# A change to a kernel

A Trainium2 kernel in raw Bass. Each change is traced through the code before it is run; then its result is given, and at the end why.

## The inputs

From the reference program:

~~~python
kernel_name = 'mk_lm_tower_d1_tok_ids1024_r4_59b096'
~~~

The reference program's inputs, by name, type and shape:

~~~text
x: int32 [16, 256]
L0_tok_W: float32 [256, 50257]
L0_attn_w_qkv: float32 [6, 256, 768]
L0_attn_w_out: float32 [6, 256, 256]
L0_attn_b_out: float32 [6, 256]
L0_attn_gamma: float32 [6, 256]
L0_attn_beta: float32 [6, 256]
L0_ffn_gate_w: float32 [256, 8]
L0_ffn_ew1: float32 [8, 256, 512]
L0_ffn_ew2: float32 [8, 256, 512]
L0_ffn_ew3: float32 [8, 512, 256]
L0_ffn_sw1: float32 [256, 512]
L0_ffn_sw2: float32 [256, 512]
L0_ffn_sw3: float32 [512, 256]
~~~

## The kernel

This version passes the check below. Parts that the changes do not touch are left out, as marked.

~~~python
from contextlib import ExitStack
import numpy as np
import concourse.bass as bass
from concourse import mybir
P = 128
def tower(nc, x_ids, tok_w, w_qkv, w_out, b_out, gamma, beta, gate_w, ew1, ew2, ew3, sw1, sw2, sw3, out):
    f32, f16, i32 = mybir.dt.float32, mybir.dt.float16, mybir.dt.int32
    ALU = mybir.AluOpType
    ACT = mybir.ActivationFunctionType
    AX = mybir.AxisListType
    NB, SEQ = x_ids.shape
    D, VOCAB = tok_w.shape
    DEPTH = w_qkv.shape[0]
    E, _, HID = ew1.shape
    TOK = NB * SEQ
    NT = TOK // P
    TB = SEQ // P
    KH = D // P
    HC = HID // P
    NE = E + 1
    ITEMS = DEPTH * NB
    EPS = 1e-5
    TOPK = 2
    W2 = 2 * P
    SHP = TOK // W2
    PAIRS = (TOK * TOPK + E * (W2 - 1)) // W2
    SLOT_TILES = 2 * PAIRS
    RING = 2
    ROUND = 6
    ROUNDS = -(-PAIRS // ROUND)
    WORDS = ROUNDS * ROUND
    assert SHP % 2 == 0 and (PAIRS - 1) % ROUND >= 1 and E ** (ROUND + 1) <= 1 << 24
    WS = 64.0
    KS = 4096.0
    PS = 256.0
    VCH = 512
    VBUF = 4
    VSTEP = VCH * VBUF
    VBLK = VCH // P
    STRETCH = 7
    VROWS = STRETCH * VSTEP
    NSTRETCH = -(-VOCAB // VROWS)
    def first_column(eng, step, j):
        v, last = step * VSTEP + j * VCH, VOCAB - VCH
        return eng.snap(v - (v > last) * (v - last)).with_bounds(min_val=0, max_val=last, guaranteed_mod_val=0, out_of_modulus=1)
    emb_rows = nc.dram_tensor("emb_rows", (VROWS, D), f32, kind="Internal").ap()
    x_rows = nc.dram_tensor("x_rows", (TOK + W2, 2 * D), f16, kind="Internal").ap()
    acc_rows = nc.dram_tensor("acc_rows", (TOK + W2, D), f32, kind="Internal").ap()
    slot_rows = nc.dram_tensor("slot_rows", (P * SLOT_TILES, 2), i32, kind="Internal").ap()
    h0_rows = nc.dram_tensor("h0_rows", (TOK, D), f32, kind="Internal").ap()
    def wait(eng, sem, value):
        if not (isinstance(value, int) and value <= 0):
            eng.wait_ge(sem, value)
    ctx = ExitStack()
    with ctx:
        def sb(name, shape, dt, where=ctx):
            return where.enter_context(nc.sbuf_tensor(name, shape, dt))
        def sem(name):
            return ctx.enter_context(nc.semaphore(name))
        X = sb("X", [P, NT, D], f32)
        W12h = sb("W12h", [P, NE, KH, 2 * HID], f16)
        W12l = sb("W12l", [P, NE, KH, 2 * HID], f16)
        W3h = sb("W3h", [P, NE, HC, D], f16)
        W3l = sb("W3l", [P, NE, HC, D], f16)
        ident = sb("ident", [P, P], f32)
        ident16 = sb("ident16", [P, P], f16)
        before = sb("before", [P, P], f16)
        ones16 = sb("ones16", [P, P], f16)
        idx = sb("idx", [P, NT], i32)
        epst = sb("epst", [P, TB], f32)
        mhalf = sb("mhalf", [P, NT], f32)
        stats = sb("stats", [P, 8, 6], f32)
        mv = sb("mv", [P, NT, 2], f32)
        rstd = sb("rstd", [P, NT], f32)
        h0b = sb("h0b", [P, 2, 4, D], f32)
        pb = [ctx.enter_context(nc.psum_tensor(f"bank{i}", [P, 512], f32)) for i in range(8)]
        s_ids = sem("s_ids")
        s_idrow = sem("s_idrow")
        s_const = sem("s_const")
        s_wload = [sem(f"s_wload{i}") for i in range(VBUF)]
        s_wtr = [sem(f"s_wtr{i}") for i in range(VBUF)]
        s_wcp = [sem(f"s_wcp{i}") for i in range(VBUF)]
        s_wst = [sem(f"s_wst{i}") for i in range(VBUF)]
        s_fstage = [sem(f"s_fstage{i}") for i in range(2)]
        s_fhi, s_flo = sem("s_fhi"), sem("s_flo")
        s_gath = [sem(f"s_gath{i}") for i in range(4)]
        s_h0st = [sem(f"s_h0st{i}") for i in range(4)]
        s_reuse, s_passed, s_passed_sp = sem("s_reuse"), sem("s_passed"), sem("s_passed_sp")
        s_id, s_idmax, s_wstage, s_gap = sem("s_id"), sem("s_idmax"), sem("s_wstage"), sem("s_gap")
        s_st, s_stat, s_var, s_rstd, s_norm = sem("s_st"), sem("s_stat"), sem("s_var"), sem("s_rstd"), sem("s_norm")
        NG4 = NT // 4
        emb = ExitStack()
        VW = [sb(f"VW{i}", [P, KH, VCH], f32, emb) for i in range(VBUF)]
        VR = [sb(f"VR{i}", [P, VBLK, D], f32, emb) for i in range(VBUF)]
        FST = [sb(f"FST{i}", [P, KH * 2 * HID + HC * D], f32, emb) for i in range(2)]
        idrow = W3l[0:1, :, :, :].rearrange("p e c n -> p (e c n)").bitcast(i32)[:, 0:TOK]
        idmax = sb("idmax", [1, 1], i32, emb)
        emb.close()
        FW12 = KH * 2 * HID
        att = ExitStack()
        WQKV = KH * 3 * D
        WL = WQKV + KH * D
        Wst = sb("Wst", [P, WL], f32, att)
        WSL = NB // 2
        WSN = WL // WSL
        Wsc = sb("Wsc", [P, WSN], f32, att)
        Wn = sb("Wn", [P, 2, WL], f16, att)
        Wc = sb("Wc", [P, 2, WL], f16, att)
        rows = sb("rows", [P, 2, 3, D], f32, att)
        xn = h0b[:, 0, 0:TB, :]
        amv = [sb(f"amv{i}", [P, TB, 2], f32, att) for i in range(2)]
        avar = sb("avar", [P, TB], f32, att)
        arstd = [sb(f"arstd{i}", [P, TB], f32, att) for i in range(2)]
        hf = h0b[:, 0, TB:2 * TB, :]
        hhl = [sb(f"hhl{i}", [P, 2, TB, D], f16, att) for i in range(2)]
        hT = [sb(f"hT{i}", [P, 2, TB, KH, P], f16, att) for i in range(2)]
        EQhl = sb("EQhl", [P, 2, KH, SEQ], f16, att)
        eqT = [sb(f"eqT{i}", [P, 2, KH, TB, P], f16, att) for i in range(2)]
        khl = sb("khl", [P, 2, TB, D], f16, att)
        vT = [sb(f"vT{i}", [P, 2, KH, SEQ], f16, att) for i in range(2)]
        MT = sb("MT", [P, 2, KH, D], f16, att)
        PR = sb("PR", [P, 2, KH, D], f16, att)
        qmax, nqmax, zq = (sb(n, [P, KH], f32, att) for n in ("qmax", "nqmax", "zq"))
        rzq = [sb(f"rzq{i}", [P, KH], f32, att) for i in range(2)]
        kmax, nkmax, zk, zks, rzks = (sb(n, [P, TB], f32, att) for n in ("kmax", "nkmax", "zk", "zks", "rzks"))
        att.close()
        s_rows = sem("s_rows")
        s_wsc, s_wnhi, s_wnlo = sem("s_wsc"), sem("s_wnhi"), sem("s_wnlo")
        s_wq, s_wk, s_wv, s_wo = sem("s_wq"), sem("s_wk"), sem("s_wv"), sem("s_wo")
        s_astat, s_amv, s_avar, s_arstd, s_xn = (sem(n) for n in ("s_astat", "s_amv", "s_avar", "s_arstd", "s_xn"))
        s_hg, s_hf, s_h, s_xb = (sem(n) for n in ("s_hg", "s_hf", "s_h", "s_xb"))
        s_hT = [sem(f"s_hT{i}") for i in range(2)]
        s_eqT = [sem(f"s_eqT{i}") for i in range(2)]
        s_q, s_qmax, s_nqmax, s_eq, s_eqhi, s_eqlo, s_rzq = (
            sem(n) for n in ("s_q", "s_qmax", "s_nqmax", "s_eq", "s_eqhi", "s_eqlo", "s_rzq"))
        s_k, s_kmax, s_nkmax, s_ek, s_zks, s_rzks, s_khi, s_klo = (
            sem(n) for n in ("s_k", "s_kmax", "s_nkmax", "s_ek", "s_zks", "s_rzks", "s_khi", "s_klo"))
        s_v, s_vhi, s_vlo = sem("s_v"), sem("s_vhi"), sem("s_vlo")
        s_m, s_mhi, s_mlo = sem("s_m"), sem("s_mhi"), sem("s_mlo")
        s_p, s_phi, s_plo = sem("s_p"), sem("s_phi"), sem("s_plo")
        s_o, s_x = sem("s_o"), sem("s_x")
        b_h, b_q, b_k, b_v, b_e, b_m, b_p, b_o = pb
        EQ = b_h[:, :].rearrange("p (k n) -> p k n", k=KH)
        EK = b_e[:, :].rearrange("p (k n) -> p k n", k=TB)
        q_ps = b_q[:, :].rearrange("p (k n) -> p k n", k=KH)
        k_ps = b_k[:, :].rearrange("p (k n) -> p k n", k=TB)
        v_ps = b_v[:, :].rearrange("p (k n) -> p k n", k=KH)
        m_ps = b_m[:, :].rearrange("p (k n) -> p k n", k=KH)
        p_ps = b_p[:, :].rearrange("p (k n) -> p k n", k=KH)
        o_ps = b_o[:, :].rearrange("p (k n) -> p k n", k=TB)
        ffn = ExitStack()
# ... lines 152 to 208 left out
        def stretches(eng):
            eng.wait_ge(s_idmax, 1)
            return eng.snap(eng.value_load(idmax[0:1, 0:1], min_val=0, max_val=VOCAB - 1) // VROWS + 1)
        def steps(eng):
            return eng.snap(stretches(eng) * STRETCH)
        def layer(u):
            return u // NB
        def seq(u):
            return u % NB
        def tiles(u):
            return X[:, bass.ds(seq(u) * TB, TB), :]
        def wview(w, part, j, k, c0, n):
            at = k * 3 * D + j * D + c0 if j < 3 else WQKV + k * D + c0
            return w[:, part, at:at + n]
        PARTS = [(0, 0), (0, 1), (1, 0)]
        AHEAD = 6
        def item_loop(eng, one, lead, prepare=False):
            def pair(h, prep):
                for p in range(2):
                    one(eng.snap(h * 2 + p), p, prep)
            for t in range(-lead, 2):
                one(t, t % 2, prepare and t >= 0)
            if not prepare:
                with eng.Fori(1, (ITEMS - AHEAD) // 2) as h:
                    pair(h, False)
            else:
                with eng.Fori(1, NB // 4) as h:
                    pair(h, True)
                with eng.Fori(NB // 4, NB // 2) as h:
                    pair(h, False)
                with eng.Fori(1, DEPTH - 1) as l:
                    with eng.Fori(0, NB // 4) as b:
                        pair(eng.snap(l * (NB // 2) + b), True)
                    with eng.Fori(NB // 4, NB // 2) as b:
                        pair(eng.snap(l * (NB // 2) + b), False)
                with eng.Fori((ITEMS - NB) // 2, (ITEMS - AHEAD) // 2) as h:
                    pair(h, False)
            for t in range(ITEMS - AHEAD, ITEMS):
                one(t, t % 2, False)
        def landed(u):
            return (u // 2 + 1) * 16
        EARLY = 2
        def have(u):
            return not isinstance(u, int) or 0 <= u < ITEMS
        @block.sync
        def _(sp):
# ... lines 255 to 257 left out
            def load_expert(e):
                if e >= 2:
                    sp.wait_ge(s_flo, e - 1)
                w1, w2, w3 = (ew1[e], ew2[e], ew3[e]) if e < E else (sw1, sw2, sw3)
                st = FST[e % 2]
                st12 = st[:, 0:FW12].rearrange("p (k w n) -> p k w n", k=KH, w=2)
                sp.dma_start(st12[:, :, 0, :], w1.rearrange("(k p) n -> p k n", p=P)).then_inc(s_fstage[e % 2], 16)
                sp.dma_start(st12[:, :, 1, :], w2.rearrange("(k p) n -> p k n", p=P)).then_inc(s_fstage[e % 2], 16)
                sp.dma_start(st[:, FW12:].rearrange("p (c n) -> p c n", c=HC),
                             w3.rearrange("(c p) n -> p c n", p=P)).then_inc(s_fstage[e % 2], 16)
            for e in range(EARLY):
                load_expert(e)
            src = tok_w.rearrange("(k p) v -> p k v", p=P)
            def load(step, v0, j):
                if not isinstance(step, int):
                    sp.wait_ge(s_wtr[j], step)
                sp.dma_start(VW[j][:, :, :], src[:, :, bass.ds(v0, VCH)]).then_inc(s_wload[j], 16)
            for j in range(VBUF):
                load(0, j * VCH, j)
            for e in range(EARLY, EARLY + 2):
                load_expert(e)
            n = steps(sp)
            with sp.Fori(1, n) as step:
                for j in range(VBUF):
                    load(step, first_column(sp, step, j), j)
            for e in range(EARLY + 2, NE):
                load_expert(e)
            for g in range(4):
                sp.wait_ge(s_gath[g], (n // STRETCH) * (16 * NT // 4))
                sp.dma_start(h0_rows.rearrange("(t p) d -> p t d", p=P)[:, g * NT // 4:(g + 1) * NT // 4, :],
                             X[:, g * NT // 4:(g + 1) * NT // 4, :]).then_inc(s_h0st[g], 16)
            sp.wait_ge(s_flo, NE)
            def stage(l):
                if l:
                    sp.wait_ge(s_wsc, WSL * l)
                sp.dma_start(Wst[:, 0:WQKV].rearrange("p (k n) -> p k n", k=KH),
                             w_qkv[l].rearrange("(k p) n -> p k n", p=P)).then_inc(s_wstage, 16)
                sp.dma_start(Wst[:, WQKV:].rearrange("p (k n) -> p k n", k=KH),
                             w_out[l].rearrange("(k p) n -> p k n", p=P)).then_inc(s_wstage, 16)
            def stage_rows(l):
                if l:
                    sp.wait_ge(s_xb, NB * (l - 1) + 1)
                for r, v in enumerate((gamma, beta, b_out)):
                    sp.dma_start(rows[:, l % 2, r, :], v[l:l + 1, :].broadcast_to([P, D])).then_inc(s_rows, 16)
            def install(l, j):
                used, ready = ((s_q, s_wq), (s_k, s_wk), (s_v, s_wv), (s_p, s_wo))[j]
                sp.wait_ge(s_wnlo, WSL * (l + 1))
                if l:
                    sp.wait_ge(used, NB * l)
                if j < 3:
                    part = lambda w, a: w[:, a, 0:WQKV].rearrange("p (k j n) -> p k j n", k=KH, j=3)[:, :, j, :]
                else:
                    part = lambda w, a: w[:, a, WQKV:]
                for a in range(2):
                    sp.dma_start(part(Wc, a), part(Wn, a)).then_inc(ready, 16)
            def turn_h(w, p):
                sp.wait_ge(s_h, w + 1)
                sp.sem_inc(s_passed_sp, 1)
                wait(sp, s_v, w - 1)
                sp.sem_inc(s_passed_sp, 1)
                sp.dma_start_transpose(hT[p][:, :, :, :, :].rearrange("p a t k n -> p (a t k) n"),
                                       hhl[p][:, :, :, :].rearrange("p a t d -> p (a t d)")).then_inc(s_hT[p], 16)
            def turn_eq(u, p):
                sp.wait_ge(s_eqlo, u + 1)
                sp.sem_inc(s_passed_sp, 1)
                wait(sp, s_m, u - 1)
                sp.sem_inc(s_passed_sp, 1)
                sp.dma_start_transpose(eqT[p][:, :, :, :, :].rearrange("p a k t n -> p (a k t) n"),
                                       EQhl[:, :, :, :].rearrange("p a k n -> p (a k n)")).then_inc(s_eqT[p], 16)
            def turns(t, p):
                if have(t + 4):
                    turn_h(t + 4 if isinstance(t, int) else sp.snap(t + 4), p)
                if have(t + 2):
                    turn_eq(t + 2 if isinstance(t, int) else sp.snap(t + 2), p)
            stage(0)
            stage_rows(0)
            for j in range(4):
                install(0, j)
            stage(1)
            stage_rows(1)
            turns(-4, 0)
            turns(-3, 1)
            for l in range(DEPTH):
                first = NB * l
                turns(first - 2, 0)
                if l:
                    install(l, 3)
                turns(first - 1, 1)
                with sp.Fori(first // 2, (first + NB) // 2 - 2) as h:
                    for p in range(2):
                        turns(sp.snap(h * 2 + p), p)
                turns(first + NB - 4, 0)
                if l + 1 < DEPTH:
                    for j in range(3):
                        install(l + 1, j)
                turns(first + NB - 3, 1)
                if l + 2 < DEPTH:
                    stage(l + 2)
                    stage_rows(l + 2)
            def load_h0(g):
                if g >= 2:
                    sp.wait_ge(s_h1, g - 1)
                sp.dma_start(h0b[:, g % 2, :, :], h0_rows.rearrange("(t p) d -> p t d", p=P)[:, 4 * g:4 * g + 4, :])\
                  .then_inc(s_h0ld[g % 2], 16)
            sp.wait_ge(s_h0st[3], 16)
            sp.wait_ge(s_h, ITEMS)
            load_h0(0)
            load_h0(1)
            sp.wait_ge(s_ffnc, 1)
            sp.dma_start(gw[:, :, :], gate_w.rearrange("(k p) e -> p k e", p=P)).then_inc(s_gw, 16)
            sp.dma_start(slot_rows.rearrange("(p t) c -> p (t c)", p=P), blank[:, :, :].rearrange("p t c -> p (t c)")).then_inc(s_blank, 16)
            for w in range(2):
                pad = slice(TOK + w * P, TOK + (w + 1) * P)
                sp.dma_start(acc_rows[pad, :], zrow[:, :]).then_inc(s_pad, 16)
                sp.dma_start(x_rows[pad, :], zrow[:, :].bitcast(f16)).then_inc(s_pad, 16)
            for g in range(NG4):
                if g + 2 < NG4:
                    load_h0(g + 2)
                sp.wait_ge(s_fxlo, g + 1)
                sp.dma_start(x_rows[g * 4 * P:(g + 1) * 4 * P, :].rearrange("(t p) d -> p t d", p=P),
                             xhl[:, g % 2, :, :, :].rearrange("p t a d -> p t (a d)")).then_inc(s_xst[g % 2], 16)
            sp.wait_ge(s_scat, 16 * TOPK * NT)
            sp.dma_start(slots[:, :, :].rearrange("p t c -> p (t c)"), slot_rows.rearrange("(p t) c -> p (t c)", p=P)).then_inc(s_slots, 16)
            for g in range(NG4):
                sp.wait_ge(s_acc, 2 * (g + 1))
                sp.dma_start(acc_rows[g * 4 * P:(g + 1) * 4 * P, :].rearrange("(t p) d -> p t d", p=P),
                             X[:, 4 * g:4 * g + 4, :]).then_inc(s_accinit, 16)
            sp.wait_ge(s_sadd, 32 * PAIRS)
            flat = out.rearrange("b s d -> (b s) d")
            for g in range(4):
                at = slice(g * TOK // 4, (g + 1) * TOK // 4)
                sp.dma_start(flat[at, :], acc_rows[at, :]).then_inc(s_out, 16)
            sp.wait_ge(s_out, 64)
        @block.gpsimd
        def _(pool):
# ... lines 393 to 404 left out
            pool.wait_ge(s_ids, 16)
            pool.sem_inc(s_reuse, 1)
            with pool.Fori(0, stretches(pool)) as q:
                for j in range(VBUF):
                    pool.wait_ge(s_wst[j], (q + 1) * (STRETCH * 16))
                pool.sem_inc(s_passed, 1)
                for t in range(NT):
                    pool.indirect_dma_start(out=X[:, t, :], out_offset=None, in_=emb_rows,
# ... lines 413 to 415 left out
                for g in range(4):
                    pool.wait_ge(s_gath[g], (q + 1) * 128)
                pool.sem_inc(s_passed, 1)
                pool.tensor_scalar(idx[:, :], idx[:, :], -VROWS, None, ALU.add).then_inc(s_reuse, 1)
                pool.wait_ge(s_reuse, q + 2)
                pool.sem_inc(s_passed, 1)
            def cut(n):
                lo = bass.ds((n % WSL) * WSN, WSN)
                pool.wait_ge(s_wnhi, n + 1)
                pool.sem_inc(s_passed, 1)
                pool.tensor_tensor(Wn[:, 1, lo], Wsc[:, :], Wn[:, 0, lo], ALU.subtract).then_inc(s_wnlo, 1)
            for g in range(4):
# ... lines 428 to 434 left out
            def one(t, p, prep):
                u, w = t + 5, t + 6
                if have(u):
                    pool.wait_ge(s_rows, 48 * (layer(u) + 1))
                    pool.wait_ge(s_xn, u + 1)
                    pool.sem_inc(s_passed, 1)
                    row = lambda r: rows[:, bass.ds(layer(u) % 2, 1), r, :].broadcast_to([P, TB, D])
                    pool.tensor_tensor(xn[:, :, :], xn[:, :, :], row(0), ALU.mult).then_inc(s_hg, 1)
                    pool.tensor_tensor(tiles(u), tiles(u), row(2), ALU.add).then_inc(s_xb, 1)
                    pool.wait_ge(s_hg, u + 1)
                    wait(pool, s_hT[1 - p], landed(u - 2))
                    pool.sem_inc(s_passed, 1)
                    h_hi, h_lo = hhl[1 - p][:, 0, :, :], hhl[1 - p][:, 1, :, :]
                    pool.tensor_tensor(h_hi, xn[:, :, :], row(1), ALU.add)
# ... lines 449 to 455 left out
                if have(w):
                    pool.wait_ge(s_avar, w + 1)
                    wait(pool, s_xn, w - 1)
                    pool.tensor_tensor(arstd[p][:, :], avar[:, :], mhalf[:, 0:TB], ALU.pow).then_inc(s_arstd, 1)
                if prep:
                    cut(t + WSL if isinstance(t, int) else pool.snap(WSL * (layer(t) + 1) + t % WSL))
            item_loop(pool, one, AHEAD, prepare=True)
            pool.wait_ge(s_x, NB + ITEMS)
# ... lines 464 to 470 left out
            def low(g):
                pool.wait_ge(s_fxhi, g + 1)
                pool.tensor_tensor(xhl[:, g % 2, :, 1, :], xf[:, g % 2, :, :], xhl[:, g % 2, :, 0, :], ALU.subtract).then_inc(s_fxlo, 1)
# ... lines 474 to 492 left out
            def gather(j):
                if j >= RING:
                    pool.wait_ge(s_tx, j - RING + 1)
                for w in range(2):
                    pool.indirect_dma_start(out=xg[j % RING][w], out_offset=None, in_=x_rows,
                                            in_offset=bass.IndirectOffsetOnAxis(ap=slots[:, 2 * j + w, 0:1], axis=0)).then_inc(s_xg[j % RING], 16)
# ... lines 499 to 501 left out
            def scatter(j):
                pool.wait_ge(s_yout, j + 1)
                if j == 0:
                    pool.wait_ge(s_accinit, 16 * NG4)
                else:
                    pool.wait_ge(s_sadd, 32 * j)
                for w in range(2):
                    pool.indirect_dma_start(out=acc_rows, out_offset=bass.IndirectOffsetOnAxis(ap=slots[:, 2 * j + w, 0:1], axis=0),
                                            in_=yout[j % 2][:, w, :], in_offset=None, compute_op=ALU.add).then_inc(s_sadd, 16)
# ... lines 511 to 516 left out
        def _(pe):
# ... lines 518 to 520 left out
            def chunk(step, j):
                pe.wait_ge(s_wload[j], (step + 1) * 16)
                if not (isinstance(step, int) and step == 0):
                    pe.wait_ge(s_wcp[j], step * 2)
                for v in range(VBLK):
                    for k in range(KH):
                        last = nc.tensor.transpose(pb[2 * j + v // 2][:, (v % 2) * D + k * P:(v % 2) * D + k * P + P],
                                                   VW[j][:, k, v * P:(v + 1) * P], ident[:, :])
                last.then_inc(s_wtr[j], 1)
# ... lines 530 to 536 left out
            def product(dst, m, lhs, rhs, sem_):
                for o in range(m):
                    last = None
                    for i, (a, b) in enumerate(PARTS):
                        for k in range(2):
                            moving = rhs(b, k)
                            to = dst[:, o, :] if len(moving.shape) == 2 else dst[:, o, :].rearrange("p (t n) -> p t n", t=TB)
                            last = mm(to, lhs(a, k, o), moving, start=(i == 0 and k == 0), stop=(i == 2 and k == 1))
                last.then_inc(sem_, 1)
            blk = lambda o: slice(o * P, (o + 1) * P)
            def one(t, p, prep):
                u = t + 2
                if have(t):
                    pe.wait_ge(s_eqT[p], landed(t))
                    pe.wait_ge(s_klo, t + 1)
                    wait(pe, s_mlo, t)
                    product(m_ps, KH, lambda a, k, o: eqT[p][:, a, o, k, :], lambda b, k: khl[:, b, k, :], s_m)
                if have(u):
                    pe.wait_ge(s_hT[p], landed(u))
                    pe.wait_ge(s_wq, 32 * (layer(u) + 1))
                    wait(pe, s_eqhi, u)
                    product(q_ps, KH, lambda a, k, o: wview(Wc, a, 0, k, o * P, P), lambda b, k: hT[p][:, b, :, k, :], s_q)
                    pe.wait_ge(s_wk, 32 * (layer(u) + 1))
                    wait(pe, s_ek, u)
                    product(k_ps, TB, lambda a, k, o: hT[p][:, a, o, k, :], lambda b, k: wview(Wc, b, 1, k, 0, D), s_k)
                if have(t):
                    pe.wait_ge(s_mlo, t + 1)
                    pe.wait_ge(s_wo, 32 * (layer(t) + 1))
                    wait(pe, s_plo, t)
                    product(p_ps, KH, lambda a, k, o: MT[:, a, k, blk(o)], lambda b, k: wview(Wc, b, 3, k, 0, D), s_p)
                if have(u):
                    pe.wait_ge(s_wv, 32 * (layer(u) + 1))
                    wait(pe, s_vlo, u)
                    product(v_ps, KH, lambda a, k, o: wview(Wc, a, 2, k, o * P, P), lambda b, k: hT[p][:, b, :, k, :], s_v)
                if have(t):
                    pe.wait_ge(s_vlo, t + 1)
                    wait(pe, s_x, t + NB)
                    pe.wait_ge(s_phi, t + 1)
                    for o in range(TB):
                        for a in range(2):
                            for k in range(KH):
                                mm(o_ps[:, o, :], vT[p][:, a, k, blk(o)], PR[:, 0, k, :], start=(o == 0 and a == 0 and k == 0), stop=False)
                    pe.wait_ge(s_plo, t + 1)
                    for o in range(TB):
                        for k in range(KH):
                            last = mm(o_ps[:, o, :], vT[p][:, 0, k, blk(o)], PR[:, 1, k, :], start=False, stop=(o == TB - 1 and k == KH - 1))
                    last.then_inc(s_o, 1)
            item_loop(pe, one, 2)
            pe.wait_ge(s_x, NB + ITEMS)
            pe.wait_ge(s_gwlo, 1)
            def turn(g):
                pe.wait_ge(s_fxlo, g + 1)
                if g >= 2:
                    pe.wait_ge(s_xT, 2 * (g - 1))
                for a in range(2):
                    dst = pb[2 * (g % 2) + a][:, :].bitcast(f16).rearrange("p (k n) -> p k n", k=KH)
                    for k in range(KH):
                        for t in range(4):
                            last = nc.tensor.transpose(dst[:, k, t * P:(t + 1) * P], xhl[:, g % 2, t, a, k * P:(k + 1) * P], ident16[:, :])
                last.then_inc(s_fT, 1)
            def route(g):
                pe.wait_ge(s_xT, 2 * (g + 1))
                if g >= 2:
                    pe.wait_ge(s_gcp, g - 1)
                for t in range(4):
                    for i, (a, b) in enumerate(PARTS):
                        for k in range(KH):
                            last = mm(pb[4 + g % 2][:, t * E:(t + 1) * E], xT[:, a, k, (4 * g + t) * P:(4 * g + t + 1) * P],
                                      gwp[:, b, k, :], start=(i == 0 and k == 0), stop=(i == 2 and k == 1))
                last.then_inc(s_gate, 1)
# ... lines 607 to 612 left out
            def ranks():
                pe.wait_ge(s_mask, 1)
                m = mask[:, :, :].rearrange("p t e -> p (t e)")
                mm(pb[6][:, 0:NT * E], before[:, :], m, start=True, stop=True)
                mm(pb[7][:, 0:NT * E], ones16[:, :], m, start=True, stop=True).then_inc(s_rank, 1)
            def cols(w, e, k, c0, n):
                if isinstance(e, int):
                    return w[:, e, k, c0:c0 + n]
                return w[:, :, :, :].rearrange("p e k n -> p (e k n)")[:, bass.ds(e + (k * w.shape[3] + c0), n)]
            def up(i, half, e, src):
                if not (isinstance(i, int) and i < 1):
                    pe.wait_ge(s_g, 2 * i + half - 1)
                for w in range(2):
# ... lines 626 to 634 left out
            def down(i, p, e):
                pe.wait_ge(s_glo, 2 * i + 2)
                if not isinstance(e, int) and not (isinstance(i, int) and i < SHP + 2):
                    pe.wait_ge(s_yout, i - SHP - 1)
                elif not (isinstance(i, int) and i < 2):
                    pe.wait_ge(s_acc, i - 1)
                for w in range(2):
# ... lines 642 to 648 left out
            def up_shared(i, half):
                up(i, half, E, lambda b, k: xT[:, b, k, bass.ds(i * W2, W2)])
# ... lines 651 to 661 left out
            def which(h):
                digits = pe.value_load(texp[0:1, bass.ds(h, 1)], min_val=0, max_val=E ** (ROUND + 1) - 1)
                at = []
                for i in range(ROUND + 1):
                    e = pe.snap((digits // E ** i) % E)
                    at.append((pe.snap(e * (KH * 2 * HID)), pe.snap(e * (HC * D))))
                return at
            def turn_slots(j, p, nth):
                pe.wait_ge(s_xg[p], 32 * nth)
                if not (isinstance(j, int) and j < 2):
                    pe.wait_ge(s_txcp, j - 1)
                dst = pb[6 + p][:, :].bitcast(f16).rearrange("p (a k n) -> p a k n", a=2, k=KH)
                for w in range(2):
                    for a in range(2):
                        for k in range(KH):
                            last = nc.tensor.transpose(dst[:, a, k, w * P:(w + 1) * P], xg[p][w][:, a * D + k * P:a * D + (k + 1) * P], ident16[:, :])
                last.then_inc(s_tx, 1)
            def up_slots(j, p, half, e):
                if half == 0:
                    pe.wait_ge(s_txcp, j + 1)
                up(j + SHP, half, e, lambda b, k: xTg[p][:, b, k, :])
            pe.wait_ge(s_texp, 1)
            turn_slots(0, 0, 1)
            def round_(h, n, first=False, last=False):
                if isinstance(h, int):
                    pair = [ROUND * h + i for i in range(-1, n + 1)]
                    nth = [ROUND // 2 * h + i for i in range(1, n // 2 + 2)]
                else:
                    pair = [pe.snap(h * ROUND + i) for i in range(-1, n + 1)]
                    nth = [pe.snap(h * (ROUND // 2) + i) for i in range(1, n // 2 + 2)]
                at = which(h)
                prev = None if first else at[0]
                at = at[1:]
                for i in range(n):
# ... lines 696 to 710 left out
        def _(act):
            A = nc.scalar.activation
            def expert_high(e):
                act.wait_ge(s_fstage[e % 2], 48 * (e // 2 + 1))
                A(W12h[:, e, :, :].rearrange("p k n -> p (k n)"), FST[e % 2][:, 0:FW12], ACT.Copy, scale=WS)
                A(W3h[:, e, :, :].rearrange("p k n -> p (k n)"), FST[e % 2][:, FW12:], ACT.Copy, scale=WS).then_inc(s_fhi, 1)
            for e in range(EARLY):
                expert_high(e)
            n = steps(act)
            def chunk(step, v0, j):
                act.wait_ge(s_wtr[j], step + 1)
                if not (isinstance(step, int) and step == 0):
                    act.wait_ge(s_wst[j], step * 16)
                A(VR[j][:, 0:2, :].rearrange("p a b -> p (a b)"), pb[2 * j][:, :], ACT.Copy).then_inc(s_wcp[j], 1)
                act.wait_ge(s_wcp[j], (step + 1) * 2)
                act.wait_ge(s_reuse, step // STRETCH + 1)
                act.dma_start(emb_rows[bass.ds(v0, VCH), :].rearrange("(v p) d -> p v d", p=P), VR[j][:, :, :]).then_inc(s_wst[j], 16)
            for j in range(VBUF):
                chunk(0, j * VCH, j)
            with act.Fori(1, n) as step:
                for j in range(VBUF):
                    r0 = first_column(act, step, j) - (step // STRETCH) * VROWS
                    chunk(step, act.snap(r0).with_bounds(min_val=0, max_val=VROWS - VCH, guaranteed_mod_val=0, out_of_modulus=1), j)
            for e in range(EARLY, NE):
                expert_high(e)
            def cut(n, l, s):
                at = bass.ds(s * WSN, WSN)
                act.wait_ge(s_wstage, 32 * (l + 1))
                wait(act, s_wnlo, n)
                A(Wsc[:, :], Wst[:, at], ACT.Copy, scale=WS).then_inc(s_wsc, 1)
                act.wait_ge(s_wsc, n + 1)
                if not (isinstance(l, int) and l == 0):
                    act.wait_ge(s_wo, 32 * l)
                A(Wn[:, 0, at], Wsc[:, :], ACT.Copy).then_inc(s_wnhi, 1)
            for n_ in range(WSL):
                cut(n_, 0, n_)
            def one(t, p, prep):
                u = t + 2
                if have(u - 1):
                    act.wait_ge(s_v, u)
                    wait(act, s_o, t)
                    A(vT[1 - p][:, 0, :, :], v_ps, ACT.Copy, scale=1.0 / WS).then_inc(s_vhi, 1)
                if have(t):
                    act.wait_ge(s_m, t + 1)
                    act.wait_ge(s_rzq, t + 1)
                    wait(act, s_p, t)
                    for k in range(KH):
                        last = A(MT[:, 0, k, :], m_ps[:, k, :], ACT.Copy, scale=rzq[p][:, k:k + 1])
                    last.then_inc(s_mhi, 1)
                if have(u - 1):
                    act.wait_ge(s_rzks, u)
                    wait(act, s_m, t + 1)
                    for k in range(TB):
                        last = A(khl[:, 0, k, :], EK[:, k, :], ACT.Copy, scale=rzks[:, k:k + 1])
                    last.then_inc(s_khi, 1)
                if have(u):
                    act.wait_ge(s_qmax, u + 1)
                    A(nqmax[:, :], qmax[:, :], ACT.Copy, scale=-1.0 / WS).then_inc(s_nqmax, 1)
                    act.wait_ge(s_nqmax, u + 1)
                    wait(act, s_eqlo, u)
                    wait(act, s_rzq, u)
                    for k in range(KH):
                        last = A(EQ[:, k, :], q_ps[:, k, :], ACT.Exp, bias=nqmax[:, k:k + 1], scale=1.0 / WS, accum_out=zq[:, k:k + 1])
                    last.then_inc(s_eq, 1)
                    if not (isinstance(u, int) and u < 1):
                        act.wait_ge(s_eqT[1 - p], landed(u - 1))
                    for k in range(KH):
                        last = A(EQhl[:, 0, k, :], q_ps[:, k, :], ACT.Exp, bias=nqmax[:, k:k + 1], scale=1.0 / WS)
                    last.then_inc(s_eqhi, 1)
                if have(t):
                    act.wait_ge(s_p, t + 1)
                    wait(act, s_o, t)
                    A(PR[:, 0, :, :], p_ps, ACT.Copy, scale=PS / (KS * WS)).then_inc(s_phi, 1)
                if have(u):
                    act.wait_ge(s_kmax, u + 1)
                    A(nkmax[:, :], kmax[:, :], ACT.Copy, scale=-1.0 / WS).then_inc(s_nkmax, 1)
                    act.wait_ge(s_nkmax, u + 1)
                    wait(act, s_klo, u)
                    for k in range(TB):
                        last = A(EK[:, k, :], k_ps[:, k, :], ACT.Exp, bias=nkmax[:, k:k + 1], scale=1.0 / WS, accum_out=zk[:, k:k + 1])
                    last.then_inc(s_ek, 1)
                    act.wait_ge(s_ek, u + 1)
                    wait(act, s_rzks, u)
                    A(zks[:, :], zk[:, :], ACT.Copy, scale=1.0 / KS).then_inc(s_zks, 1)
                if prep:
                    l = layer(t) + 1
                    cut(t + WSL if isinstance(t, int) else act.snap(WSL * l + t % WSL), l, t % WSL)
            item_loop(act, one, 2, prepare=True)
            act.wait_ge(s_gw, 16)
            A(gwp[:, 0, :, :], gw[:, :, :], ACT.Copy).then_inc(s_gwhi, 1)
            def turned(g):
                act.wait_ge(s_fT, g + 1)
                for a in range(2):
                    A(xT[:, a, :, g * 4 * P:(g + 1) * 4 * P],
                      pb[2 * (g % 2) + a][:, :].bitcast(f16).rearrange("p (k n) -> p k n", k=KH), ACT.Copy).then_inc(s_xT, 1)
            for g in range(NG4):
                act.wait_ge(s_xf, g + 1)
                if g >= 2:
                    act.wait_ge(s_fT, g - 1)
                    act.wait_ge(s_xst[g % 2], 16 * (g // 2))
                A(xhl[:, g % 2, :, 0, :], xf[:, g % 2, :, :], ACT.Copy).then_inc(s_fxhi, 1)
                if g:
                    turned(g - 1)
            turned(NG4 - 1)
            act.wait_ge(s_gap, 1)
            A(gexp[:, :], gap[:, :], ACT.Exp).then_inc(s_gexp, 1)
            for w in range(2):
                act.wait_ge(s_xst[w], 16 * NG4 // 2)
            def gate(i, p, half, between=None):
                n = 2 * i + half
                act.wait_ge(s_h12, n + 1)
                if not (isinstance(i, int) and i < 1):
                    act.wait_ge(s_g, n - 1)
                A(silu[:, half, :, :], pb[2 * half][:, :].rearrange("p (c n) -> p c n", c=2), ACT.Silu, scale=1.0 / WS).then_inc(s_silu, 1)
                if between:
                    between()
                act.wait_ge(s_g, n + 1)
                if half == 0 and not (isinstance(i, int) and i < 2):
                    act.wait_ge(s_y, i - 1)
                A(gThl[:, p, 0, 2 * half:2 * half + 2, :], gT32[:, half, :, :], ACT.Copy).then_inc(s_ghi, 1)
            for i in range(2):
                gate(i, i, 0)
                gate(i, i, 1)
            with act.Fori(1, SHP // 2) as h:
                for p in range(2):
                    i = act.snap(h * 2 + p)
                    gate(i, p, 0)
                    gate(i, p, 1)
            def turned_slots(j, p):
                act.wait_ge(s_tx, j + 1)
                A(xTg[p], pb[6 + p][:, :].bitcast(f16).rearrange("p (a k n) -> p a k n", a=2, k=KH), ACT.Copy)\
                    .then_inc(s_txcp, 1)
            turned_slots(0, 0)
            with act.Fori(0, PAIRS // 2) as h:
                j = act.snap(h * 2)
                gate(j + SHP, 0, 0, lambda: turned_slots(j + 1, 1))
                gate(j + SHP, 0, 1)
                gate(j + SHP + 1, 1, 0, lambda: turned_slots(j + 2, 0))
                gate(j + SHP + 1, 1, 1)
            gate(PAIRS - 1 + SHP, 0, 0)
            gate(PAIRS - 1 + SHP, 0, 1)
        @block.vector
        def _(dve):
            V = nc.vector
            dve.wait_ge(s_idrow, 16)
            V.tensor_reduce(idmax[:, 0:1], idrow[:, :], AX.X, ALU.max).then_inc(s_idmax, 1)
            dve.wait_ge(s_idmax, 1)
            def expert_low(e):
                dve.wait_ge(s_fstage[e % 2], 48 * (e // 2 + 1))
                dve.wait_ge(s_fhi, e + 1)
                V.scalar_tensor_tensor(W12l[:, e, :, :].rearrange("p k n -> p (k n)"), FST[e % 2][:, 0:FW12], WS,
                                       W12h[:, e, :, :].rearrange("p k n -> p (k n)"), ALU.mult, ALU.subtract)
                V.scalar_tensor_tensor(W3l[:, e, :, :].rearrange("p k n -> p (k n)"), FST[e % 2][:, FW12:], WS,
                                       W3h[:, e, :, :].rearrange("p k n -> p (k n)"), ALU.mult, ALU.subtract).then_inc(s_flo, 1)
            for e in range(EARLY):
                expert_low(e)
            n = steps(dve)
            def chunk(step, j):
                dve.wait_ge(s_wtr[j], step + 1)
                if not (isinstance(step, int) and step == 0):
                    dve.wait_ge(s_wst[j], step * 16)
                V.tensor_copy(VR[j][:, 2:4, :].rearrange("p a b -> p (a b)"), pb[2 * j + 1][:, :]).then_inc(s_wcp[j], 1)
# ... lines 873 to 879 left out
            def first_stats(g):
                dve.wait_ge(s_gath[g], (n // STRETCH) * 128)
                if g:
                    dve.wait_ge(s_stat, 8 * g)
                for t in range(8 * g, 8 * g + 8):
                    V.bn_stats(stats[:, t % 8, :], X[:, t, :]).then_inc(s_st, 1)
                dve.wait_ge(s_st, 8 * (g + 1))
                for t in range(8 * g, 8 * g + 8):
                    V.bn_aggr(mv[:, t, :], stats[:, t % 8:t % 8 + 1, :]).then_inc(s_stat, 1)
# ... lines 889 to 898 left out
            def norm(w, p):
                dve.wait_ge(s_arstd, w + 1)
                wait(dve, s_hf, w)
                for k in range(TB):
                    last = V.tensor_scalar(xn[:, k, :], X[:, bass.ds(seq(w) * TB + k, 1), :].rearrange("p a n -> p (a n)"),
                                           amv[p][:, k, 0:1], arstd[p][:, k:k + 1], ALU.subtract, ALU.mult)
                last.then_inc(s_xn, 1)
            def add(t):
                dve.wait_ge(s_o, t + 1)
                dve.wait_ge(s_xb, t + 1)
                V.scalar_tensor_tensor(tiles(t), o_ps, 1.0 / PS, tiles(t), ALU.mult, ALU.add).then_inc(s_x, 1)
            def one(t, p, prep):
                u, w = t + 2, t + 6
# ... lines 912 to 916 left out
                if have(u - 1):
                    dve.wait_ge(s_vhi, u)
                    V.scalar_tensor_tensor(vT[1 - p][:, 1, :, :], v_ps, 1.0 / WS, vT[1 - p][:, 0, :, :], ALU.mult, ALU.subtract).then_inc(s_vlo, 1)
                if have(t):
                    dve.wait_ge(s_mhi, t + 1)
# ... lines 922 to 924 left out
                if have(u):
                    dve.wait_ge(s_q, u + 1)
                    wait(dve, s_nqmax, u)
                    V.tensor_reduce(qmax[:, :], q_ps, AX.X, ALU.max).then_inc(s_qmax, 1)
                    dve.wait_ge(s_k, u + 1)
                    wait(dve, s_nkmax, u)
                    V.tensor_reduce(kmax[:, :], k_ps, AX.X, ALU.max).then_inc(s_kmax, 1)
                if have(u - 1):
# ... lines 933 to 938 left out
                if have(t):
                    dve.wait_ge(s_phi, t + 1)
                    V.scalar_tensor_tensor(PR[:, 1, :, :], p_ps, PS / (KS * WS), PR[:, 0, :, :], ALU.mult, ALU.subtract).then_inc(s_plo, 1)
                if have(w):
                    dve.wait_ge(s_x, w + 1)
                    for k in range(TB):
                        V.bn_stats(stats[:, k, :], X[:, bass.ds(seq(w) * TB + k, 1), :].rearrange("p a n -> p (a n)")).then_inc(s_astat, 1)
                if have(u):
                    dve.wait_ge(s_eqhi, u + 1)
                    V.reciprocal(rzq[p][:, :], zq[:, :]).then_inc(s_rzq, 1)
                    if have(w):
                        dve.wait_ge(s_astat, (w + 1) * TB)
                        wait(dve, s_avar, w - 1)
                    V.tensor_tensor(EQhl[:, 1, :, :], EQ[:, :, :], EQhl[:, 0, :, :], ALU.subtract).then_inc(s_eqlo, 1)
                if have(w):
                    if not have(u):
                        dve.wait_ge(s_astat, (w + 1) * TB)
                        wait(dve, s_avar, w - 1)
                    for k in range(TB):
                        last = V.bn_aggr(amv[p][:, k, :], stats[:, k:k + 1, :])
# ... lines 959 to 962 left out
            def gates_out(g):
                dve.wait_ge(s_gate, g + 1)
                V.tensor_copy(gates[:, 4 * g:4 * g + 4, :], pb[4 + g % 2][:, 0:4 * E].rearrange("p (t e) -> p t e", t=4)).then_inc(s_gcp, 1)
            dve.wait_ge(s_gwhi, 1)
            V.tensor_tensor(gwp[:, 1, :, :], gw[:, :, :], gwp[:, 0, :, :], ALU.subtract).then_inc(s_gwlo, 1)
            def add_h0(g):
                x4 = X[:, 4 * g:4 * g + 4, :]
                dve.wait_ge(s_h0ld[g % 2], 16 * (g // 2 + 1))
                V.tensor_tensor(x4, x4, h0b[:, g % 2, :, :], ALU.add).then_inc(s_h1, 1)
                dve.wait_ge(s_h1, g + 1)
                half = 4 * (g % 2)
                for t in range(4):
                    V.bn_stats(stats[:, half + t, :], X[:, 4 * g + t, :]).then_inc(s_st, 1)
                dve.wait_ge(s_st, NT + 4 * (g + 1))
                for t in range(4):
                    V.bn_aggr(mv[:, 4 * g + t, :], stats[:, half + t:half + t + 1, :]).then_inc(s_stat, 1)
# ... lines 979 to 994 left out
            def link(ins):
                count[0] += 1
                ins.then_inc(s_route, 1)
                dve.wait_ge(s_route, count[0])
# ... lines 999 to 1019 left out
            V.tensor_tensor(mask[:, :, :], hot[:, 0, :, :], hot[:, 1, :, :], ALU.add).then_inc(s_mask, 1)
            link(V.tensor_scalar(pay[:, :, :, 1].bitcast(f32), prob[:, :, :], 1.0 / WS, None, ALU.mult))
            def gated(i, half):
                n = 2 * i + half
                dve.wait_ge(s_silu, n + 1)
                if not (isinstance(i, int) and i < 1):
                    dve.wait_ge(s_ghi, n - 1)
                V.scalar_tensor_tensor(gT32[:, half, :, :], pb[2 * half + 1][:, :].rearrange("p (c n) -> p c n", c=2), 1.0 / WS,
                                       silu[:, half, :, :], ALU.mult, ALU.mult).then_inc(s_g, 1)
            def glow(i, p, half):
                c = slice(2 * half, 2 * half + 2)
                dve.wait_ge(s_ghi, 2 * i + half + 1)
                V.tensor_tensor(gThl[:, p, 1, c, :], gT32[:, half, :, :], gThl[:, p, 0, c, :], ALU.subtract).then_inc(s_glo, 1)
            def share(i, p):
                dve.wait_ge(s_y, i + 1)
                x = X[:, bass.ds(2 * i, 2), :].rearrange("p a n -> p (a n)")
                V.scalar_tensor_tensor(x, pb[4 + p][:, :], 1.0 / WS, x, ALU.mult, ALU.add).then_inc(s_acc, 1)
            for half in range(2):
                gated(0, half)
# ... lines 1039 to 1091 left out
            with dve.Fori(1, SHP // 2) as h:
                for p in range(2):
                    i = dve.snap(h * 2 + p)
                    gated(i, 0)
                    glow(i, p, 0)
                    share(dve.snap(i - 1), 1 - p)
                    gated(i, 1)
                    glow(i, p, 1)
            share(SHP - 1, 1)
            def weigh(j, p):
                dve.wait_ge(s_y, j + SHP + 1)
                if not (isinstance(j, int) and j < 2):
                    dve.wait_ge(s_sadd, (j - 1) * 32)
                for w in range(2):
                    by = slots[:, bass.ds(2 * j + w, 1), 1:2].bitcast(f32).rearrange("p a n -> p (a n)")
                    last = V.tensor_scalar(yout[p][:, w, :], pb[4 + p][:, w * D:(w + 1) * D], by, None, ALU.mult)
                last.then_inc(s_yout, 1)
            def slots_pair(j, p, first=False):
                gated(j + SHP, 0)
                glow(j + SHP, p, 0)
                if not first:
                    weigh(j - 1, 1 - p)
                gated(j + SHP, 1)
                glow(j + SHP, p, 1)
# ... lines 1116 to 1118 left out
            with dve.Fori(1, PAIRS // 2) as h:
                for p in range(2):
                    slots_pair(dve.snap(h * 2 + p), p)
            slots_pair(PAIRS - 1, 0)
            weigh(PAIRS - 1, 0)
_INS = ["x", "L0_tok_W", "L0_attn_w_qkv", "L0_attn_w_out", "L0_attn_b_out", "L0_attn_gamma", "L0_attn_beta",
        "L0_ffn_gate_w", "L0_ffn_ew1", "L0_ffn_ew2", "L0_ffn_ew3", "L0_ffn_sw1", "L0_ffn_sw2", "L0_ffn_sw3"]
def kernel(**inputs):
# ... lines 1127 to 1130 left out
    for name in _INS:
        a = np.ascontiguousarray(inputs[name])
        arrays[f"in_{name}"] = a
        args.append(nc.dram_tensor(f"in_{name}", a.shape, mybir.dt.from_np(a.dtype), kind="ExternalInput").ap())
    shape = (*inputs["x"].shape, inputs["L0_tok_W"].shape[0])
    args.append(nc.dram_tensor("out_rows", shape, mybir.dt.float32, kind="ExternalOutput").ap())
# ... lines 1137 to 1139 left out
~~~

## The check

Each version is built for the chip and then run in the instruction-level simulator with its race detector on. The run must end, and the outputs must be finite and agree with the reference within bounds. A version can fail by a data race, a semaphore race, a deadlock, NaN or inf, wrong values, a read of memory that it has not written, or a refusal by the build. The simulator fills memory that was never written with NaN and refuses most reads of bytes that still belong to an earlier tile.

## Change 1, to the kernel above

~~~diff
--- before.py
+++ after.py
@@ -85,7 +85,7 @@
         s_fhi, s_flo = sem("s_fhi"), sem("s_flo")
         s_gath = [sem(f"s_gath{i}") for i in range(4)]
         s_h0st = [sem(f"s_h0st{i}") for i in range(4)]
-        s_reuse, s_passed, s_passed_sp = sem("s_reuse"), sem("s_passed"), sem("s_passed_sp")
+        s_reuse, s_passed, s_passed_sp, s_passed_act = sem("s_reuse"), sem("s_passed"), sem("s_passed_sp"), sem("s_passed_act")
         s_id, s_idmax, s_wstage, s_gap = sem("s_id"), sem("s_idmax"), sem("s_wstage"), sem("s_gap")
         s_st, s_stat, s_var, s_rstd, s_norm = sem("s_st"), sem("s_stat"), sem("s_var"), sem("s_rstd"), sem("s_norm")
         NG4 = NT // 4
@@ -317,18 +317,9 @@
                 sp.sem_inc(s_passed_sp, 1)
                 sp.dma_start_transpose(hT[p][:, :, :, :, :].rearrange("p a t k n -> p (a t k) n"),
                                        hhl[p][:, :, :, :].rearrange("p a t d -> p (a t d)")).then_inc(s_hT[p], 16)
-            def turn_eq(u, p):
-                sp.wait_ge(s_eqlo, u + 1)
-                sp.sem_inc(s_passed_sp, 1)
-                wait(sp, s_m, u - 1)
-                sp.sem_inc(s_passed_sp, 1)
-                sp.dma_start_transpose(eqT[p][:, :, :, :, :].rearrange("p a k t n -> p (a k t) n"),
-                                       EQhl[:, :, :, :].rearrange("p a k n -> p (a k n)")).then_inc(s_eqT[p], 16)
             def turns(t, p):
                 if have(t + 4):
                     turn_h(t + 4 if isinstance(t, int) else sp.snap(t + 4), p)
-                if have(t + 2):
-                    turn_eq(t + 2 if isinstance(t, int) else sp.snap(t + 2), p)
             stage(0)
             stage_rows(0)
             for j in range(4):
@@ -792,6 +783,12 @@
                     act.wait_ge(s_ek, u + 1)
                     wait(act, s_rzks, u)
                     A(zks[:, :], zk[:, :], ACT.Copy, scale=1.0 / KS).then_inc(s_zks, 1)
+                    act.wait_ge(s_eqlo, u + 1)
+                    act.sem_inc(s_passed_act, 1)
+                    wait(act, s_m, u - 1)
+                    act.sem_inc(s_passed_act, 1)
+                    act.dma_start_transpose(eqT[p][:, :, :, :, :].rearrange("p a k t n -> p (a k) t n"),
+                                            EQhl[:, :, :, :].rearrange("p a k n -> p (a k n)")).then_inc(s_eqT[p], 16)
                 if prep:
                     l = layer(t) + 1
                     cut(t + WSL if isinstance(t, int) else act.snap(WSL * l + t % WSL), l, t % WSL)
~~~

### Trace

1. The diff, hunk by hunk.
- Hunk 1 adds the semaphore `s_passed_act`.
- Hunk 2 removes `turn_eq` from the sync block and its call in `turns`. With it go SP's waits on `s_eqlo >= u + 1` and `s_m >= u - 1`, two increments of `s_passed_sp`, and the transpose `EQhl` to `eqT[p]` that adds 16 to `s_eqT[p]`. `turn_h` (`hhl[p]` to `hT[p]`, `s_hT[p]`) stays on SP.
- Hunk 3 puts the same two waits, two increments of `s_passed_act` and the same transpose on ACT, inside `if have(u)` of `one`, after the `zks` copy, with `u = t + 2`.

2. Indices and legality. The old call was `turn_eq(t + 2, p)` with p the parity of t (`turns(-4, 0)`, `turns(-3, 1)`, `turns(first - 2, 0)`). ACT's `item_loop(act, one, 2, ...)` gives `u = t + 2` and `p = t % 2`, so u runs from 0 to ITEMS - 1 with unchanged parity. `s_eqT[0]` gets 16 at u = 0, 2, 4; `landed(0) = 16`, `landed(2) = 32`, matching. Both operands are f16 SBUF tensors and ACT is an HWDGE issuer, so the transpose itself is legal. No printed line waits on `s_passed_sp` or `s_passed_act`.

3. Can ACT's new wait `s_eqlo >= u + 1` close a cycle? DVE raises it in its `one(t)`, after `dve.wait_ge(s_eqhi, u + 1)` and after earlier waits on `s_vhi >= u`, `s_mhi >= t + 1`, `s_phi >= t + 1`. ACT raises all four earlier in the same `one(t)`. At t = -2: ACT raises `s_eqhi` to 1, DVE subtracts, `s_eqlo` = 1, ACT issues. At t = 0: `s_mhi` = 1, `s_eqhi` = 3, `s_phi` = 1 precede the wait `s_eqlo >= 3`. DVE's `s_x >= w + 1` = 7 is met by the first NB counts or by adds of earlier items. Lines 912 to 916, 922 to 924 and 933 to 938 of DVE's `one` are left out; the printed lines form no cycle.

4. `wait(act, s_m, u - 1)` asks `s_m >= t + 1`, which ACT already passed at `act.wait_ge(s_m, t + 1)` in the same trip; for u = 0 and 1 the value is at most 0 and is skipped. It guards `eqT[p]` against PE's read for item u - 2. Closed.

5. Consumers of `s_eqT`. ACT in `one(t + 1)` waits `s_eqT[1 - p] >= landed(u - 1)` before overwriting `EQhl[:, 0]`; that DMA was issued by ACT itself one trip earlier. DVE's write of `EQhl[:, 1]` follows `s_eqhi`, so it is behind the same wait. PE reads `eqT[p]` after `pe.wait_ge(s_eqT[p], landed(t))`, issued two trips earlier. At the last trip, u = ITEMS - 1 is issued at t = ITEMS - 3 and read at t = ITEMS - 1. One DMA per semaphore is in flight: the increment for u + 2 follows `s_m >= u + 1`, which follows PE's wait for u. The data of `eqT` and `EQhl` stays ordered.

6. What did SP lose with the waits? `turn_h(w)` writes `hT[p]` after `s_h >= w + 1` and `s_v >= w - 1`; the v product is PE's last reader of `hT[p]` for item w - 2, after q and k. `install` waits on `s_wnlo` and on `s_q`, `s_k`, `s_v`, `s_p >= NB * l`; `stage` on `s_wsc`; `stage_rows` on `s_xb >= NB * (l - 1) + 1`. Is `rows[:, l % 2]` still safe? `stage_rows(l + 2)` waits `s_xb >= NB * (l + 1) + 1`, raised by the first item of layer l + 1, and SP has by then passed `s_h` for that layer's second item in `turns(first + NB - 3, 1)`, so layer l's reads are finished. `load_h0` overwrites `h0b` after `s_h >= ITEMS`, its own wait. These buffers keep their own guards.

7. Semaphore side on `s_hT[p]`. The increment for w + 2 follows `s_v >= w + 1`, which follows PE's wait `landed(w)`. Pool's `wait(pool, s_hT[1 - p], landed(u - 2))` for item u precedes `s_h >= u + 1`, which SP needs before the next increment of that semaphore. Neither ordering used `turn_eq`.

8. The streams. Before the change every `dma_start_transpose` was issued from SP: one stream. After it, `hT` transposes come from SP and `eqT` transposes from ACT. The Trainium skill, "DMA: Bandwidth & Descriptors", states that transposes issued from SP and those issued from ACT are two streams, that in flight together they can corrupt both destinations, and that only a wait on the earlier stream's full completion count makes them safe. Is there such a wait?
- SP before `turn_h(w)`: `s_h`, `s_v`, none on `s_eqT`.
- ACT before the new DMA: `s_eqlo`, `s_m`, none on `s_hT`.

9. Is the order implied through other engines? ACT's transpose for u follows `s_q >= u + 1` (through `s_qmax`), hence `hT` of item u has landed; it says nothing of items u + 1 and u + 2. SP's `turn_h(u + 2)` needs `s_v >= u + 1`, raised by PE's v product in `one(t)` with t = u - 2. Before that point PE has waited only for `s_eqT` of item t. With numbers: at t = -2 PE runs q, k, v for item 0 and `s_v` = 1; SP may issue `turn_h(2)` at once, given `s_h >= 3`. ACT issues the `eqT[0]` transpose for item 0 once `s_eqlo` = 1. PE first waits on `hT` of item 2 at t = 0, and on `s_eqT[0] >= 16` also at t = 0. Neither DMA waits for the other's completion. In a middle trip, t = 10: `turn_h(14)` is released by `s_v` = 13 and the `eqT` transpose of item 12 by `s_eqlo` = 13, both in the same trip, again unordered. The pair recurs up to u = ITEMS - 3.

10. What kind of failure is this? The two DMAs touch disjoint tensors (`hhl`, `hT` against `EQhl`, `eqT`), so no byte is shared; what they share unordered is the crossbar. The same skill page says status and semaphore counts stay normal, so no hang follows. How the build or the race detector reports such a pair, the Trainium skill does not say.

11. Weighing. No deadlock, semaphore race or buffer race appears in the printed lines (steps 3 to 7). The one fault is structural and present from the first trip on: two transpose streams with no completion wait between them (steps 8, 9). The forecast is a failure on that pair, most likely reported as an unordered-access race between the SP transpose of `hT` and the ACT transpose of `eqT`. A refusal at build ranks second, and a pass is possible if the check does not track the crossbar.

Verdict before the run: it fails with a data race (chance of passing: 30 in 100).

### Result

The version failed with a data race.

~~~text
RaceCondition: Serialization hazard (transpose DMA then transpose DMA): the earlier instruction completes at semaphore $162 >= 16 and engine Activation has only waited for $162 >= 0 when the current instruction issues; two descriptor streams (different issuing engines or SWDGE queues) may have crossbar transposes in flight at the same time. On trn2 both complete with status ok while whole source rows can land in the wrong columns of both destinations. Make that engine wait for the value the earlier instruction completes at, its full completion count: a smaller count, or waiting only until the earlier instruction has issued, is not enough.
Earlier instruction:
I-221 :  SP DmaTransposeAnt out=[dt.float16@hT1_set:[[1024, 128], [128, 8], [1, 128]]] in=[dt.float16@hhl1_set:[[1024, 128], [1, 1024]]] tile_src_rows=16 tile_src_cols=128  update:S[s_hT1]+=16
Current instruction:
I-9287 : ACT DmaTransposeAnt out=[dt.float16@eqT0_set:[[1024, 128], [128, 8], [1, 128]]] in=[dt.float16@EQhl_set:[[1024, 128], [1, 1024]]] tile_src_rows=16 tile_src_cols=128  update:S[s_eqT0]+=16
~~~

## Trying a fix

Steps 8 and 9 found this: SP's `hT1` transpose (I-221) completes at `s_hT1` ($162) >= 16, while ACT, issuing `eqT0` (I-9287), has waited only for 0. A repair that keeps the two streams needs full-count waits in both directions, because `turn_h` equally lacks one on `s_eqT`.

~~~diff
--- before.py
+++ after.py
@@ -315,4 +315,6 @@
                 sp.sem_inc(s_passed_sp, 1)
                 wait(sp, s_v, w - 1)
+                sp.sem_inc(s_passed_sp, 1)
+                wait(sp, s_eqT[1 - p], landed(w - 3))
                 sp.sem_inc(s_passed_sp, 1)
                 sp.dma_start_transpose(hT[p][:, :, :, :, :].rearrange("p a t k n -> p (a t k) n"),
@@ -787,4 +789,8 @@
                     act.sem_inc(s_passed_act, 1)
                     wait(act, s_m, u - 1)
+                    for v, b in ((u + 1, 1 - p), (u + 2, p)):
+                        if have(v):
+                            act.sem_inc(s_passed_act, 1)
+                            wait(act, s_hT[b], landed(v))
                     act.sem_inc(s_passed_act, 1)
                     act.dma_start_transpose(eqT[p][:, :, :, :, :].rearrange("p a k t n -> p (a k) t n"),
~~~

ACT now issues `eqT` for u only after `hT` of u + 1 and u + 2 landed, and SP issues `hT` for w only after `eqT` of w - 3 landed: the old single-stream order. A cycle is the main risk, but `hT` of u + 2 needs `s_v >= u + 1`, which uses nothing ACT does after this DMA. The guard `have` covers the tail. Left-out DVE and Pool lines leave some doubt. Chance of passing: 84 in 100.

The patched version passed the check.

The run confirms that the patched version passes, but it was not run on a chip. The patch cures the fault: each stream waits for the other's full counts. At ACT the wait for u + 1 adds order only at u = 0; later items have it from the preceding trip. Transposes from SP and ACT no longer overlap. The forecast's no-cycle argument leaves out `s_h >= u + 3`, which `turn_h` also needs and left-out Pool lines raise. The run tested both hunks only together.

## Why change 1 failed

The deciding rule is in the Trainium skill, "DMA: Bandwidth & Descriptors": crossbar transposes issued from SP and from ACT are separate streams, and the later must wait for the earlier's full completion count. Before the change no wait ordered `turn_h` against the `eqT` transpose in every case either; what protected them was that both came from SP, one stream.

A chip is exposed too: the skill page reports source rows landing in wrong columns of both destinations with status ok when the streams overlap. This kernel on a chip: not run.

The trace in hindsight. The forecast was right. Step 8 decided it: two streams, with no direct wait on the other's semaphore on either side. Step 9 noted that ACT learns "nothing of items u + 1 and u + 2" but worked only pairs two items apart, `turn_h(2)` and `turn_h(14)`; the reported pair is the earlier `turn_h(1)` against `eqT[0]`, one item apart. It also missed the pair three items apart: `s_v >= u + 2` lets SP issue `turn_h(u + 3)` when PE has waited only for `eqT` of item u - 1. SP's added wait for w - 3 closes that one. The result settles step 10's doubt: the race detector tracks the crossbar, and the build does not refuse. Step 3 rested on left-out DVE lines and unprinted first counts of `s_x`; step 7 on the unprinted increment of `s_h`. The failing run stopped early; the patched version ran to the end and showed no second fault, but its added waits order more than steps 3 to 7 had to work with.

To carry over. When a change moves a transposing DMA to another issuing engine, list every transposing DMA by stream, GpSimd's gathers with transpose included. Check for each pair from two streams that the later is issued only after the earlier's full completion count. Start with the prologue transposes, some of whose waits are skipped; disjoint tensors do not protect them.
